# A change to a kernel

A Trainium2 kernel in raw Bass. Each change is traced through the code before it is run; then its result is given, and at the end why.

## The inputs

The reference program's inputs, by name, type and shape:

~~~text
x: float32 [4, 256, 256]
ctx_1024: float32 [4, 256, 128]
g_xattn: float32 [1]
g_ffn: float32 [1]
L0_xattn_in_proj_w: float32 [256, 128]
L0_xattn_conv_w: float32 [256, 4]
L0_xattn_conv_b: float32 [256]
L0_xattn_x_proj_w: float32 [40, 256]
L0_xattn_dt_proj_w: float32 [256, 8]
L0_xattn_dt_proj_b: float32 [256]
L0_xattn_A_log: float32 [256, 16]
L0_xattn_D: float32 [256]
L0_ffn_gate_w: float32 [256, 8]
L0_ffn_gate_b: float32 [8]
L0_ffn_expert_w: float32 [8, 256, 256]
L0_ffn_expert_b: float32 [8, 256]
~~~

## The kernel

This version passes the check below. Parts that the changes do not touch are left out, as marked.

~~~python
from contextlib import ExitStack
import concourse.bass as bass
from concourse import mybir
F32 = mybir.dt.float32
BF16 = mybir.dt.bfloat16
U32 = mybir.dt.uint32
ALU = mybir.AluOpType
ACT = mybir.ActivationFunctionType
P = 128
NB = 4
L = 256
DC = 4
DI = 256
DM = 128
NS = 16
DR = 8
NE = 8
H = DI // P
STRIP = 32
NJ = P // STRIP
GC = P // NS
NK = STRIP // GC
SB = H * NK
STEPS = NB * SB
NT = L // P
XD = DR + 2 * P
BANK = 512
JB = BANK // L
NU = NJ // JB
PARTS = 3
EPS = 1e-5
RESET = 1.0e30
A_LEAST = 1e-27
PAIR = 2
UNITS = NT * NE
RING = 4
SUM_LAG = 2
COLS = {}
_at = 0
for _name, _n in (("conv_w", H * DC), ("conv_b", H), ("dt_b", H), ("a_log", H * NK * NJ), ("d", H), ("g", 2),
# ... lines 41 to 43 left out
NCOLS = _at
PREPARE = (("dt_lo", -13), ("b_rep", -13), ("c_rep", -12), ("dt0", -12), ("dt1", -11), ("soft", -10), ("delta", -9),
# ... lines 46 to 48 left out
FINISH = (("gate", 2), ("residual", 3), ("normalize", 5), ("choose", 6))
UNITS_FROM = 7
UNITS_PER_STEP = 3
def schedule():
    at = [[] for _ in range(STEPS + 1)]
    for b in range(1, NB):
        for name, step in PREPARE_1 if b == 1 else PREPARE:
            at[(0 if b == 1 else SB * b) + step].append((name, b))
    for b in range(NB - 1):
        for name, step in FINISH:
            at[min(SB * (b + 1) + step, STEPS)].append((name, b))
    left = []
    for b in range(NB - 1):
        step = SB * (b + 1) + UNITS_FROM
        for unit in range(UNITS):
            here = [("expert", b, unit)] + [("combine", b, unit // NE)] * (unit % NE == NE - 1)
            if step < STEPS:
                at[step] += here
                step += unit % UNITS_PER_STEP == UNITS_PER_STEP - 1
            else:
                left += here
    b = NB - 1
    tail = at[STEPS]
    tail.append(("gate", b))
    for name, ahead in (("residual", 3), ("normalize", 4), ("choose", 4)):
        tail += left[:ahead] + [(name, b)]
        left = left[ahead:]
    tail += left
    for unit in range(UNITS):
        tail += [("expert", b, unit)] + [("combine", b, unit // NE)] * (unit % NE == NE - 1)
    return at
SCHEDULE = schedule()
def flamingo_block(nc, ctxt, inpt, xpt, dtwt, vecs, ident_in, pick_in, gather_in, x_in, ew_in, eb_in, out):
    es = ExitStack()
    with es:
        def sb(name, shape, dt=F32):
            return es.enter_context(nc.sbuf_tensor(name, shape, dt))
        def pb(name, shape):
            return es.enter_context(nc.psum_tensor(name, shape, F32))
        def sem(name):
            return es.enter_context(nc.semaphore(name))
        turn = nc.dram_tensor("turn", (NB, PARTS * 2 * H, P, L), BF16).ap()
# ... lines 91 to 95 left out
        ident = sb("ident", [P, P])
        spread = sb("spread", [PARTS * STRIP, NK, P], BF16)
        gather = sb("gather", [P, NK, STRIP])
        xs = sb("xs", [P, NB, H, L])
        ew = sb("ew", [P, 2, NE * DI])
        eb = sb("eb", [P, NE * DI // P])
        a_exp = sb("a_exp", [P, H * NK * NJ])
        a_neg = sb("a_neg", [P, H * NK * NJ])
        tanh_g = sb("tanh_g", [P, 2])
        half_tanh = sb("half_tanh", [P, 1])
        gate_z = sb("gate_z", [P, NB, H, L])
        stats = sb("stats", [P, NB * H, 6])
        moments = sb("moments", [P, NB * H, 2])
        var_eps = sb("var_eps", [P, NB * H])
# ... lines 110 to 115 left out
        conv = sb("conv", [P, H, NB * L])
# ... lines 117 to 125 left out
        sp_fix = sb("sp_fix", [P, H, L])
        vals = sb("vals", [P, 2, H, L])
        vals_rest = sb("vals_rest", [P, 2, H, L])
        parts = sb("parts", [P, PARTS, 2, H, L], BF16)
        stack = sb("stack", [PARTS * STRIP, 2, 2, H * NJ, L], BF16)
        dbu = sb("dbu", [P, 3, BANK])
        state = sb("state", [P, RING, NJ * L])
# ... lines 133 to 135 left out
        x1 = sb("x1", [P, NB, NT, DI])
# ... lines 137 to 147 left out
        mask1 = sb("mask1", [P, NT, NE])
        mask = sb("mask", [P, NB, NT, NE])
        relus = sb("relus", [P, 2, NE * DI])
        res = sb("res", [P, NB, NT, DI])
        delta_ps = pb("delta_ps", [P, 3, BANK])
        du_ps = pb("du_ps", [P, 2, BANK])
        y_ps = pb("y_ps", [P, H, L])
        work = pb("work", [P, 2, BANK])
        ld_ctx = [sem(f"ld_ctx{q}") for q in range(NB // PAIR)]
        ld_w, ld_xp, ld_vec, ld_sel, ld_x = sem("ld_w"), sem("ld_xp"), sem("ld_vec"), sem("ld_sel"), sem("ld_x")
        ld_eb, ld_ew, eb_moved = sem("ld_eb"), sem("ld_ew"), sem("eb_moved")
        turned_out, turned_in, stored = sem("turned_out"), sem("turned_in"), sem("stored")
        ones_made, eb_split = sem("ones_made"), sem("eb_split")
        z_vars, z_rstd, z_bias, z_gated = sem("z_vars"), sem("z_rstd"), sem("z_bias"), sem("z_gated")
        tanh_done, a_exped, a_made = sem("tanh_done"), sem("a_exped"), sem("a_made")
        in_ready, tap_done, conv_done, u_done = sem("in_ready"), sem("tap_done"), sem("conv_done"), sem("u_done")
        sp_abs_done, sp_exped, sp_lned = sem("sp_abs_done"), sem("sp_exped"), sem("sp_lned")
        vals_done, high_done, rest_done, mid_done, low_done = (
            sem("vals_done"), sem("high_done"), sem("rest_done"), sem("mid_done"), sem("low_done"))
        work_ready = sem("work_ready")
        work_free = [sem(f"work_free{s}") for s in range(2)]
        delta_ready, du_ready, dbu_done, da_ready = (
            sem("delta_ready"), sem("du_ready"), sem("dbu_done"), sem("da_ready"))
        scanned, scaled, summed, y_read = sem("scanned"), sem("scaled"), sem("summed"), sem("y_read")
        yz_done, x1_vars, x1_rstd, xn_done = sem("yz_done"), sem("x1_vars"), sem("x1_rstd"), sem("xn_done")
        masks_done, relu_done, res_done = sem("masks_done"), sem("relu_done"), sem("res_done")
        dve_step = sem("dve_step")
        def in_bank(q, h):
            return (delta_ps[:, 0, :], delta_ps[:, 1, :], du_ps[:, 0, :], du_ps[:, 1, :])[q * H + h]
        def v(name, i=None):
            s = vec[:, COLS[name]]
            return s if i is None else s[:, i:i + 1]
# ... lines 180 to 182 left out
        def enlist(*item):
            order[item] = len(order)
        for task in all_tasks:
# ... lines 186 to 196 left out
            elif kind == "expert":
                enlist(*task)
        def open_slot(pe, *item):
            k = order[item]
            if k >= 2:
                pe.wait_ge(work_free[k % 2], k // 2)
            return work[:, k % 2, 0:L]
        def await_slot(eng, *item):
            eng.wait_ge(work_ready, order[item] + 1)
            return work[:, order[item] % 2, 0:L]
        def await_read(eng, *item):
            k = order[item]
            eng.wait_ge(work_free[k % 2], k // 2 + 1)
        def free_of(*item):
            return work_free[order[item] % 2]
        block = es.enter_context(nc.Block())
        @block.sync
        def _(sp):
            sp.dma_start(w_in[:], inpt).then_inc(ld_w, 16)
            for q in range(NB // PAIR):
                cols = slice(q * PAIR * L, (q + 1) * PAIR * L)
                sp.dma_start(ctx[:, cols], ctxt[:, cols]).then_inc(ld_ctx[q], 16)
            sp.dma_start(w_xp[:], xpt).then_inc(ld_xp, 16)
            sp.dma_start(w_dt[:], dtwt).then_inc(ld_xp, 16)
            sp.dma_start(spread[:], pick_in).then_inc(ld_sel, 16)
            sp.dma_start(gather[:], gather_in).then_inc(ld_sel, 16)
            sp.dma_start(ident[:], ident_in).then_inc(ld_sel, 16)
            def turn_parts(b):
                sp.wait_ge(high_done, b + 1)
                sp.wait_ge(mid_done, b + 1)
                sp.wait_ge(low_done, b + 1)
                sp.dma_start(turn[b].rearrange("a p l -> p a l"),
                             parts[:].rearrange("p a v h l -> p (a v h) l")).then_inc(turned_out, 16)
                sp.wait_ge(turned_out, 16 * (b + 1))
                if b >= 2:
                    sp.wait_ge(delta_ready, NU * SB * (b - 1))
                    sp.wait_ge(du_ready, NU * SB * (b - 1))
                for part in range(PARTS):
                    source = turn[b, part * 2 * H:(part + 1) * 2 * H].rearrange("vh (j c) l -> c (vh j) l", c=STRIP)
                    sp.dma_start(stack[part * STRIP:(part + 1) * STRIP, b % 2].rearrange("c v n l -> c (v n) l"),
                                 source).then_inc(turned_in, 16)
            def store(b, t):
                sp.wait_ge(res_done, b * NT + t + 1)
                sp.dma_start(out[b, t * P:(t + 1) * P, :], res[:, b, t, :]).then_inc(stored, 16)
            turn_parts(0)
            sp.dma_start(ew[:], ew_in).then_inc(ld_ew, 16)
            sp.wait_ge(eb_split, 5)
            for part in range(PARTS):
                sp.dma_start(eb_rows[part:part + 1, :], ebp[:, part, :]).then_inc(eb_moved, 16)
            for tasks in SCHEDULE:
                for task in tasks:
                    if task[0] == "low":
                        turn_parts(task[1])
                    if task[0] == "combine":
                        store(task[1], task[2])
            sp.wait_ge(turned_in, 16 * NB * PARTS)
            sp.wait_ge(stored, 16 * NB * NT)
        @block.gpsimd
        def _(pool):
            nc.gpsimd.memset(ones[:], 1.0).then_inc(ones_made, 1)
            pool.wait_ge(ld_eb, 16)
            nc.gpsimd.tensor_copy(ebp[:, 0, :], eb[:]).then_inc(eb_split, 1)
            pool.wait_ge(eb_split, 1)
            nc.gpsimd.tensor_tensor(eb_rest[:], eb[:], ebp[:, 0, :], ALU.subtract).then_inc(eb_split, 1)
            pool.wait_ge(eb_split, 2)
            nc.gpsimd.tensor_copy(ebp[:, 1, :], eb_rest[:]).then_inc(eb_split, 1)
            pool.wait_ge(eb_split, 3)
            nc.gpsimd.tensor_tensor(eb[:], eb_rest[:], ebp[:, 1, :], ALU.subtract).then_inc(eb_split, 1)
            pool.wait_ge(eb_split, 4)
            nc.gpsimd.tensor_copy(ebp[:, 2, :], eb[:]).then_inc(eb_split, 1)
            pool.wait_ge(ld_vec, 16)
            pool.wait_ge(z_vars, 1)
            nc.gpsimd.tensor_tensor(rstd[:], var_eps[:], v("power"), ALU.pow).then_inc(z_rstd, 1)
            def rest(b):
                pool.wait_ge(high_done, b + 1)
                if b:
                    pool.wait_ge(mid_done, b)
                nc.gpsimd.tensor_tensor(vals_rest[:], vals[:], parts[:, 0], ALU.subtract).then_inc(rest_done, 1)
            def low(b):
                pool.wait_ge(mid_done, b + 1)
                if b:
                    pool.wait_ge(turned_out, 16 * b)
                nc.gpsimd.tensor_tensor(parts[:, 2], vals_rest[:], parts[:, 1], ALU.subtract).then_inc(low_done, 1)
            def power(b):
                pool.wait_ge(x1_vars, b + 1)
                nc.gpsimd.tensor_tensor(rstd2[:, b, :], var_eps2[:, b, :], v("power")[:, 0:NT],
                                        ALU.pow).then_inc(x1_rstd, 1)
            run = {"rest": rest, "low": low, "residual": power}
            rest(0)
            low(0)
            for i in range(STEPS):
                b = i // SB
                pool.wait_ge(scanned, NU * (i + 1))
                if i >= RING:
                    pool.wait_ge(summed, i - RING + 1)
                c_wide = c_rep[:, b % 3, :].rearrange("p (a l) -> p a l", a=1).broadcast_to([P, NJ, L])
                nc.gpsimd.tensor_tensor(scaled_state[:, i % RING], state[:, i % RING, :].rearrange("p (j l) -> p j l", j=NJ),
                                        c_wide, ALU.mult).then_inc(scaled, 1)
                for task in SCHEDULE[i]:
                    if task[0] in run:
                        run[task[0]](*task[1:])
            for task in SCHEDULE[STEPS]:
                if task[0] in run:
                    run[task[0]](*task[1:])
        @block.scalar
        def _(act):
            act.dma_start(vec[:], vecs).then_inc(ld_vec, 16)
            act.dma_start(xs[:], x_in.rearrange("b (h p) l -> p (b h) l", p=P)).then_inc(ld_x, 16)
            act.dma_start(eb[:], eb_in).then_inc(ld_eb, 16)
            act.wait_ge(ld_vec, 16)
            nc.scalar.activation(tanh_g[:], v("g"), ACT.Tanh).then_inc(tanh_done, 1)
            for q in range(NB // PAIR):
                cols = slice(q * PAIR * L, (q + 1) * PAIR * L)
                for h in range(H):
                    act.wait_ge(in_ready, H * q + h + 1)
                    nc.scalar.activation(conv[:, h, cols], in_bank(q, h),
                                         ACT.Identity, bias=v("conv_b", h),
                                         scale=v("conv_w", h * DC + DC - 1)).then_inc(tap_done, 1)
                for h in range(H):
                    act.wait_ge(conv_done, H * q + h + 1)
                    nc.scalar.activation(u[:, q * PAIR:(q + 1) * PAIR, h, :],
                                         conv[:, h, cols].rearrange("p (b l) -> p b l", b=PAIR),
                                         ACT.Silu).then_inc(u_done, 1)
            act.wait_ge(z_bias, 1)
            for b in range(NB):
                for h in range(H):
                    t = b * H + h
                    nc.scalar.activation(gate_z[:, b, h, :], xs[:, b, h, :], ACT.Silu, scale=rstd[:, t:t + 1],
                                         bias=neg_mean_rstd[:, t:t + 1]).then_inc(z_gated, 1)
            nc.scalar.preload_act_table_set("natural_log_exp_and_others")
            nc.scalar.activation(a_exp[:], v("a_log"), ACT.Exp).then_inc(a_exped, 1)
            def copy_rep(name, rep, b):
                if b >= 3:
                    act.wait_ge(dbu_done, NU * SB * (b - 2))
                    act.wait_ge(scaled, SB * (b - 2))
                ps = await_slot(act, name, b)
                nc.scalar.activation(rep[:, b % 3, :], ps, ACT.Copy).then_inc(free_of(name, b), 1)
            def soften(h, b):
                ps = await_slot(act, f"dt{h}", b)
                if b:
                    act.wait_ge(vals_done, b)
                nc.scalar.activation(sp_abs[:, h, :], ps, ACT.Abs, bias=v("dt_b", h)).then_inc(sp_abs_done, 1)
                nc.scalar.activation(sp_relu[:, h, :], ps, ACT.Relu, bias=v("dt_b", h)).then_inc(
                    free_of(f"dt{h}", b), 1)
            def soft(b):
                act.wait_ge(sp_abs_done, H * (b + 1))
                nc.scalar.activation(sp_exp[:], sp_abs[:], ACT.Exp, scale=-1.0).then_inc(sp_exped, 1)
                act.wait_ge(sp_exped, b + 1)
                nc.scalar.activation(sp_ln[:], sp_exp[:], ACT.Ln, bias=1.0).then_inc(sp_lned, 1)
            def high(b):
                act.wait_ge(vals_done, b + 1)
                if b:
                    act.wait_ge(turned_out, 16 * b)
                nc.scalar.activation(parts[:, 0], vals[:], ACT.Copy).then_inc(high_done, 1)
            def mid(b):
                act.wait_ge(rest_done, b + 1)
                nc.scalar.activation(parts[:, 1], vals_rest[:], ACT.Copy).then_inc(mid_done, 1)
            def copy_xnt(b):
                for t in range(NT):
                    ps = await_slot(act, "xt", b, t)
                    nc.scalar.activation(xnt[:, b, t], ps.rearrange("p (k c) -> p k c", k=2), ACT.Copy).then_inc(
                        free_of("xt", b, t), 1)
            def expert(b, unit):
                tile, e = b * NT + unit // NE, unit % NE
                if e == 0:
                    act.wait_ge(masks_done, b + 1)
                    if tile >= 2:
                        act.wait_ge(res_done, tile - 1)
                ps = await_slot(act, "expert", b, unit)
                nc.scalar.activation(relus[:, tile % 2, e * DI:(e + 1) * DI], ps, ACT.Relu,
                                     scale=mask[:, b, unit // NE, e:e + 1]).then_inc(free_of("expert", b, unit), 1)
            run = {"b_rep": lambda b: copy_rep("b_rep", b_rep, b), "c_rep": lambda b: copy_rep("c_rep", c_rep, b),
                   "dt0": lambda b: soften(0, b), "dt1": lambda b: soften(1, b), "soft": soft, "high": high,
                   "mid": mid, "normalize": copy_xnt, "expert": expert}
            for name in ("b_rep", "c_rep", "dt0", "dt1", "soft", "high", "mid"):
                run[name](0)
            act.wait_ge(a_made, 1)
            for i in range(STEPS):
                for m in range(NU * i, NU * i + NU):
                    act.wait_ge(delta_ready, m + 1)
                    for j in range(JB):
                        at = m % (NU * SB) * JB + j
                        strip = delta_ps[:, m % 3, j * L:(j + 1) * L]
                        ins = nc.scalar.activation(strip, strip, ACT.Exp, scale=a_neg[:, at:at + 1])
                    ins.then_inc(da_ready, 1)
                for task in SCHEDULE[i]:
                    if task[0] in run:
# ... lines 384 to 388 left out
        def _(dve):
            steps = [0]
            def link(ins):
                steps[0] += 1
                ins.then_inc(dve_step, 1)
                dve.wait_ge(dve_step, steps[0])
            dve.wait_ge(ld_x, 16)
            for t in range(NB * H):
                last = nc.vector.bn_stats(stats[:, t, :], xs[:, t // H, t % H, :])
            link(last)
            for t in range(NB * H):
                last = nc.vector.bn_aggr(moments[:, t, :], stats[:, t, :])
            link(last)
            nc.vector.tensor_scalar(var_eps[:], moments[:, :, 1], EPS, None, ALU.add).then_inc(z_vars, 1)
            def convolve(q):
                cols = slice(q * PAIR * L, (q + 1) * PAIR * L)
                step_of = [0] * H
                for lag in range(1, DC):
                    for h in range(H):
                        ps = in_bank(q, h).rearrange("p (b l) -> p b l", b=PAIR)
                        acc = conv[:, h, cols].rearrange("p (b l) -> p b l", b=PAIR)
                        if lag == 1:
                            dve.wait_ge(tap_done, H * q + h + 1)
                        else:
                            dve.wait_ge(dve_step, step_of[h])
                        ins = nc.vector.scalar_tensor_tensor(
                            out=acc[:, :, lag:], in0=ps[:, :, :L - lag], scalar=v("conv_w", h * DC + DC - 1 - lag),
                            in1=acc[:, :, lag:], op0=ALU.mult, op1=ALU.add)
                        if lag < DC - 1:
                            steps[0] += 1
                            step_of[h] = steps[0]
                            ins.then_inc(dve_step, 1)
                        else:
                            ins.then_inc(conv_done, 1)
            for q in range(NB // PAIR):
                convolve(q)
            dve.wait_ge(z_rstd, 1)
            nc.vector.scalar_tensor_tensor(out=neg_mean_rstd[:], in0=moments[:, :, 0], scalar=-1.0, in1=rstd[:],
                                           op0=ALU.mult, op1=ALU.mult).then_inc(z_bias, 1)
            dve.wait_ge(a_exped, 1)
            nc.vector.tensor_scalar(a_neg[:], a_exp[:], A_LEAST, -1.0, ALU.max, ALU.mult).then_inc(a_made, 1)
            dve.wait_ge(tanh_done, 1)
            link(nc.vector.tensor_scalar(half_tanh[:], tanh_g[:, 1:2], 0.5, None, ALU.mult))
            def copy_dt_lo(b):
                ps = await_slot(dve, "dt_lo", b)
                nc.vector.tensor_copy(dt_lo[:, b % 2, :], ps[0:DR, :]).then_inc(free_of("dt_lo", b), 1)
            def delta(b):
                dve.wait_ge(sp_exped, b + 1)
                link(nc.vector.tensor_scalar(sp_rest[:], sp_exp[:], 1.0, -1.0, ALU.add, ALU.add))
                link(nc.vector.tensor_tensor(sp_fix[:], sp_exp[:], sp_rest[:], ALU.subtract))
                dve.wait_ge(sp_lned, b + 1)
                link(nc.vector.tensor_tensor(sp_rest[:], sp_ln[:], sp_fix[:], ALU.add))
                if b:
                    dve.wait_ge(rest_done, b)
                link(nc.vector.tensor_tensor(vals[:, 0], sp_relu[:], sp_rest[:], ALU.add))
                dve.wait_ge(u_done, H * (b // PAIR + 1))
                link(nc.vector.tensor_tensor(vals[:, 1], vals[:, 0], u[:, b], ALU.mult))
                nc.vector.memset(vals[:, 0, :, 0:1], RESET).then_inc(vals_done, 1)
            def make_dbu(m):
                b = m // (NU * SB)
                dve.wait_ge(du_ready, m + 1)
                if m % (NU * SB) == 0:
                    await_read(dve, "b_rep", b)
                if m >= 3:
                    dve.wait_ge(scanned, m - 2)
                b_wide = b_rep[:, b % 3, :].rearrange("p (a l) -> p a l", a=1).broadcast_to([P, JB, L])
                nc.vector.tensor_tensor(dbu[:, m % 3, :].rearrange("p (j l) -> p j l", j=JB),
                                        du_ps[:, m % 2, :].rearrange("p (j l) -> p j l", j=JB), b_wide,
                                        ALU.mult).then_inc(dbu_done, 1)
            def scan(m):
                dve.wait_ge(dbu_done, m + 1)
                dve.wait_ge(da_ready, m + 1)
                if m % NU == 0 and m >= NU * RING:
                    dve.wait_ge(scaled, m // NU - RING + 1)
                cols = slice(m % NU * BANK, (m % NU + 1) * BANK)
                nc.vector.tensor_tensor_scan(state[:, m // NU % RING, cols], delta_ps[:, m % 3, :], dbu[:, m % 3, :],
                                             0.0, ALU.mult, ALU.add).then_inc(scanned, 1)
            def gate(b):
                dve.wait_ge(summed, (b + 1) * SB)
                for h in range(H):
                    ins = nc.vector.scalar_tensor_tensor(out=yd[:, h, :], in0=u[:, b, h, :], scalar=v("d", h),
                                                         in1=y_ps[:, h, :], op0=ALU.mult, op1=ALU.add)
                ins.then_inc(y_read, 1)
                dve.wait_ge(y_read, b + 1)
                dve.wait_ge(z_gated, H * (b + 1))
                nc.vector.tensor_tensor(yz[:], yd[:], gate_z[:, b], ALU.mult).then_inc(yz_done, 1)
            def residual(b):
# ... lines 476 to 486 left out
                link(last)
                nc.vector.tensor_scalar(var_eps2[:, b, :], moments2[:, b, :, 1], EPS, None, ALU.add).then_inc(
                    x1_vars, 1)
            def normalize(b):
                dve.wait_ge(x1_rstd, b + 1)
                for t in range(NT):
                    if b:
                        await_read(dve, "xt", b - 1, t)
                    nc.vector.tensor_scalar(xn[:, t, :], x1[:, b, t, :], moments2[:, b, t, 0:1], rstd2[:, b, t:t + 1],
                                            ALU.subtract, ALU.mult).then_inc(xn_done, 1)
            def choose(b):
                ps = await_slot(dve, "logits", b)
                gate_b = v("gate_b").rearrange("p (a e) -> p a e", a=1).broadcast_to([P, NT, NE])
                nc.vector.tensor_tensor(logits[:], ps[:, 0:NT * NE].rearrange("p (t e) -> p t e", t=NT), gate_b,
                                        ALU.add).then_inc(free_of("logits", b), 1)
                await_read(dve, "logits", b)
                for t in range(NT):
                    last = nc.vector.max(top[:, t, :], logits[:, t, :])
# ... lines 505 to 512 left out
                                                   ALU.is_equal)
                link(last)
                nc.vector.tensor_tensor(mask[:, b], mask0[:], mask1[:], ALU.add).then_inc(masks_done, 1)
            def combine(b, t):
                s = (b * NT + t) % 2
                for e in (NE - 2, NE - 1):
                    await_read(dve, "expert", b, t * NE + e)
                width = NE * DI // 2
                while width >= DI:
                    link(nc.vector.tensor_tensor(relus[:, s, 0:width], relus[:, s, 0:width],
                                                 relus[:, s, width:2 * width], ALU.add))
                    width //= 2
                nc.vector.scalar_tensor_tensor(out=res[:, b, t, :], in0=relus[:, s, 0:DI], scalar=half_tanh[:, 0:1],
                                               in1=x1[:, b, t, :], op0=ALU.mult, op1=ALU.add).then_inc(res_done, 1)
            run = {"dt_lo": copy_dt_lo, "delta": delta, "gate": gate, "residual": residual, "normalize": normalize,
                   "choose": choose, "combine": combine}
            copy_dt_lo(0)
            delta(0)
            make_dbu(0)
# ... lines 532 to 543 left out
        def _(pe):
            pe.wait_ge(ld_w, 16)
            for q in range(NB // PAIR):
                pe.wait_ge(ld_ctx[q], 16)
                for h in range(H):
                    nc.tensor.matmul(in_bank(q, h), w_in[:, h * P:(h + 1) * P],
                                     ctx[:, q * PAIR * L:(q + 1) * PAIR * L], start=True,
                                     stop=True).then_inc(in_ready, 1)
            def project_u(name, cols, b):
                pe.wait_ge(u_done, H * (b // PAIR + 1))
                ps = open_slot(pe, name, b)
                for h in range(H):
                    ins = nc.tensor.matmul(ps[0:cols.stop - cols.start, :], w_xp[:, h, cols], u[:, b, h, :],
                                           start=(h == 0), stop=(h == H - 1))
                ins.then_inc(work_ready, 1)
            def project_dt(h, b):
                await_read(pe, "dt_lo", b)
                ps = open_slot(pe, f"dt{h}", b)
                nc.tensor.matmul(ps, w_dt[:, h * P:(h + 1) * P], dt_lo[:, b % 2, :], start=True,
                                 stop=True).then_inc(work_ready, 1)
            def spread_unit(m):
                b, s = divmod(m // NU, SB)
                h, k = divmod(s, NK)
                strips = slice(h * NJ + m % NU * JB, h * NJ + (m % NU + 1) * JB)
                if m == 0:
                    pe.wait_ge(ld_sel, 48)
                    pe.wait_ge(conv_done, H * NB // PAIR)
                if m % (NU * SB) == 0:
                    pe.wait_ge(turned_in, 16 * PARTS * (b + 1))
                if m >= 2:
                    pe.wait_ge(dbu_done, m - 1)
                nc.tensor.matmul(du_ps[:, m % 2, :], spread[:, k, :], stack[:, b % 2, 1, strips, :], start=True,
                                 stop=True).then_inc(du_ready, 1)
                if m >= 3:
                    pe.wait_ge(scanned, m - 2)
                nc.tensor.matmul(delta_ps[:, m % 3, :], spread[:, k, :], stack[:, b % 2, 0, strips, :],
                                 start=True, stop=True).then_inc(delta_ready, 1)
            def sum_states(i):
                b, s = divmod(i, SB)
                h, k = divmod(s, NK)
                pe.wait_ge(scaled, i + 1)
                if s == 0 and b:
                    pe.wait_ge(y_read, b)
                for j in range(NJ):
                    ins = nc.tensor.matmul(y_ps[j * STRIP:(j + 1) * STRIP, h, :], gather[:, k, :],
                                           scaled_state[:, i % RING, j, :], start=(k == 0), stop=(k == NK - 1))
                ins.then_inc(summed, 1)
            def turn_y(b):
                pe.wait_ge(yz_done, b + 1)
                for t in range(NT):
                    ps = open_slot(pe, "yt", b, t)
                    for h in range(H):
                        ins = nc.tensor.transpose(ps[:, h * P:(h + 1) * P], yz[:, h, t * P:(t + 1) * P], ident[:])
                    ins.then_inc(work_ready, 1)
            def turn_xn(b):
                for t in range(NT):
                    pe.wait_ge(xn_done, b * NT + t + 1)
                    ps = open_slot(pe, "xt", b, t)
                    for k in range(2):
                        ins = nc.tensor.transpose(ps[:, k * P:(k + 1) * P], xn[:, t, k * P:(k + 1) * P], ident[:])
                    ins.then_inc(work_ready, 1)
            def choose(b):
                for t in range(NT):
                    await_read(pe, "xt", b, t)
                ps = open_slot(pe, "logits", b)
                gate_w = v("gate_w").rearrange("p (k e) -> p k e", k=2)
                for t in range(NT):
                    for k in range(2):
                        ins = nc.tensor.matmul(ps[:, t * NE:(t + 1) * NE], xnt[:, b, t, k, :], gate_w[:, k, :],
                                               start=(k == 0), stop=(k == 1))
                ins.then_inc(work_ready, 1)
            def expert(b, unit):
                t, e = divmod(unit, NE)
                cols = slice(e * DI, (e + 1) * DI)
                if b == 0 and unit == 0:
                    pe.wait_ge(ld_ew, 16)
                    pe.wait_ge(eb_moved, 16 * PARTS)
                    pe.wait_ge(ones_made, 1)
                ps = open_slot(pe, "expert", b, unit)
                nc.tensor.matmul(ps, ones[:], eb_rows[:, cols], start=True, stop=False)
                for k in range(2):
                    ins = nc.tensor.matmul(ps, xnt[:, b, t, k, :], ew[:, k, cols], start=False, stop=(k == 1))
                ins.then_inc(work_ready, 1)
# ... lines 627 to 650 left out
def kernel(x, ctx_1024, g_xattn, g_ffn, L0_xattn_in_proj_w, L0_xattn_conv_w, L0_xattn_conv_b, L0_xattn_x_proj_w,
# ... lines 652 to 657 left out
    def halves(a):
        a = np.asarray(a).reshape(H, P, -1)
        return a.transpose(1, 0, 2).reshape(P, -1)
    def rows(a):
        return np.broadcast_to(np.asarray(a).reshape(1, -1), (P, np.asarray(a).size))
    a_log = np.asarray(L0_xattn_A_log).reshape(H, NJ, NK, GC, NS).transpose(3, 4, 0, 2, 1).reshape(P, H * NK * NJ)
    vecs = np.concatenate([
        halves(L0_xattn_conv_w), halves(L0_xattn_conv_b), halves(L0_xattn_dt_proj_b), a_log, halves(L0_xattn_D),
        rows(g_xattn), rows(g_ffn), rows(L0_ffn_gate_b), halves(L0_ffn_gate_w),
        rows(np.arange(NE, dtype=np.float32)), rows(np.full(NB * H, -0.5, np.float32))], axis=1)
    choice = np.zeros((STRIP, NK, GC, NS), np.float32)
# ... lines 669 to 671 left out
    choice = choice.reshape(STRIP, NK, P)
    xp = np.asarray(L0_xattn_x_proj_w)
    xp = np.concatenate([xp[:DR], np.tile(xp[DR:DR + NS], (GC, 1)), np.tile(xp[DR + NS:], (GC, 1))], axis=0)
    arrays = {
# ... lines 676 to 680 left out
        "ident_in": np.eye(P, dtype=np.float32),
        "pick_in": np.tile(choice, (PARTS, 1, 1)).astype(ml_dtypes.bfloat16),
        "gather_in": choice.transpose(2, 1, 0),
        "x_in": np.asarray(x),
        "ew_in": np.asarray(L0_ffn_expert_w).reshape(NE, 2, P, DI).transpose(2, 1, 0, 3).reshape(P, 2, NE * DI),
        "eb_in": np.asarray(L0_ffn_expert_b).reshape(P, NE * DI // P),
    }
    arrays = {k: np.ascontiguousarray(a) for k, a in arrays.items()}
    nc = bacc.Bacc("TRN2", target_bir_lowering=False, num_devices=1)
    aps = {k: nc.dram_tensor(k, a.shape, mybir.dt.from_np(a.dtype), kind="ExternalInput").ap()
           for k, a in arrays.items()}
    out = nc.dram_tensor("out", (NB, L, DI), F32, kind="ExternalOutput").ap()
# ... lines 693 to 695 left out
~~~

## The check

Each version is built for the chip and then run in the instruction-level simulator with its race detector on. The run must end, and the outputs must be finite and agree with the reference within bounds. A version can fail by a data race, a semaphore race, a deadlock, NaN or inf, wrong values, a read of memory that it has not written, or a refusal by the build. The simulator fills memory that was never written with NaN and refuses most reads of bytes that still belong to an earlier tile.

## Change 1, to the kernel above

~~~diff
--- before.py
+++ after.py
@@ -34,6 +34,7 @@
 PAIR = 2
 UNITS = NT * NE
 RING = 4
+DIRECT = 3
 SUM_LAG = 2
 COLS = {}
 _at = 0
@@ -49,6 +50,9 @@
 FINISH = (("gate", 2), ("residual", 3), ("normalize", 5), ("choose", 6))
 UNITS_FROM = 7
 UNITS_PER_STEP = 3
+def extra(b, unit):
+    tile, e = divmod(unit, NE)
+    return {NE // 2 - 1: [("fold", b, tile)], NE - 1: [("combine", b, tile)]}.get(e, [])
 def schedule():
     at = [[] for _ in range(STEPS + 1)]
     for b in range(1, NB):
@@ -61,7 +65,7 @@
     for b in range(NB - 1):
         step = SB * (b + 1) + UNITS_FROM
         for unit in range(UNITS):
-            here = [("expert", b, unit)] + [("combine", b, unit // NE)] * (unit % NE == NE - 1)
+            here = [("expert", b, unit)] + extra(b, unit)
             if step < STEPS:
                 at[step] += here
                 step += unit % UNITS_PER_STEP == UNITS_PER_STEP - 1
@@ -75,10 +79,10 @@
         left = left[ahead:]
     tail += left
     for unit in range(UNITS):
-        tail += [("expert", b, unit)] + [("combine", b, unit // NE)] * (unit % NE == NE - 1)
+        tail += [("expert", b, unit)] + extra(b, unit)
     return at
 SCHEDULE = schedule()
-def flamingo_block(nc, ctxt, inpt, xpt, dtwt, vecs, ident_in, pick_in, gather_in, x_in, ew_in, eb_in, out):
+def flamingo_block(nc, ctxt, inpt, xpt, dtwt, vecs, ident_in, pick_in, gather_in, direct_in, x_in, ew_in, eb_in, out):
     es = ExitStack()
     with es:
         def sb(name, shape, dt=F32):
@@ -96,6 +100,7 @@
         ident = sb("ident", [P, P])
         spread = sb("spread", [PARTS * STRIP, NK, P], BF16)
         gather = sb("gather", [P, NK, STRIP])
+        direct = sb("direct", [P, DIRECT, NJ, P])
         xs = sb("xs", [P, NB, H, L])
         ew = sb("ew", [P, 2, NE * DI])
         eb = sb("eb", [P, NE * DI // P])
@@ -126,7 +131,7 @@
         sp_fix = sb("sp_fix", [P, H, L])
         vals = sb("vals", [P, 2, H, L])
         vals_rest = sb("vals_rest", [P, 2, H, L])
-        parts = sb("parts", [P, PARTS, 2, H, L], BF16)
+        parts = sb("parts", [P, 2, PARTS, 2, H, L], BF16)
         stack = sb("stack", [PARTS * STRIP, 2, 2, H * NJ, L], BF16)
         dbu = sb("dbu", [P, 3, BANK])
         state = sb("state", [P, RING, NJ * L])
@@ -148,13 +153,13 @@
         mask1 = sb("mask1", [P, NT, NE])
         mask = sb("mask", [P, NB, NT, NE])
         relus = sb("relus", [P, 2, NE * DI])
-        res = sb("res", [P, NB, NT, DI])
         delta_ps = pb("delta_ps", [P, 3, BANK])
         du_ps = pb("du_ps", [P, 2, BANK])
         y_ps = pb("y_ps", [P, H, L])
         work = pb("work", [P, 2, BANK])
         ld_ctx = [sem(f"ld_ctx{q}") for q in range(NB // PAIR)]
         ld_w, ld_xp, ld_vec, ld_sel, ld_x = sem("ld_w"), sem("ld_xp"), sem("ld_vec"), sem("ld_sel"), sem("ld_x")
+        ld_direct = sem("ld_direct")
         ld_eb, ld_ew, eb_moved = sem("ld_eb"), sem("ld_ew"), sem("eb_moved")
         turned_out, turned_in, stored = sem("turned_out"), sem("turned_in"), sem("stored")
         ones_made, eb_split = sem("ones_made"), sem("eb_split")
@@ -170,7 +175,7 @@
             sem("delta_ready"), sem("du_ready"), sem("dbu_done"), sem("da_ready"))
         scanned, scaled, summed, y_read = sem("scanned"), sem("scaled"), sem("summed"), sem("y_read")
         yz_done, x1_vars, x1_rstd, xn_done = sem("yz_done"), sem("x1_vars"), sem("x1_rstd"), sem("xn_done")
-        masks_done, relu_done, res_done = sem("masks_done"), sem("relu_done"), sem("res_done")
+        masks_done, folded, res_done = sem("masks_done"), sem("folded"), sem("res_done")
         dve_step = sem("dve_step")
         def in_bank(q, h):
             return (delta_ps[:, 0, :], delta_ps[:, 1, :], du_ps[:, 0, :], du_ps[:, 1, :])[q * H + h]
@@ -209,6 +214,12 @@
             eng.wait_ge(work_free[k % 2], k // 2 + 1)
         def free_of(*item):
             return work_free[order[item] % 2]
+        def fold(eng, alu, b, t):
+            s = (b * NT + t) % 2
+            for e in (NE // 2 - 2, NE // 2 - 1):
+                await_read(eng, "expert", b, t * NE + e)
+            alu.tensor_tensor(relus[:, s, 0:2 * DI], relus[:, s, 0:2 * DI], relus[:, s, 2 * DI:4 * DI],
+                              ALU.add).then_inc(folded, 1)
         block = es.enter_context(nc.Block())
         @block.sync
         def _(sp):
@@ -220,13 +231,14 @@
             sp.dma_start(w_dt[:], dtwt).then_inc(ld_xp, 16)
             sp.dma_start(spread[:], pick_in).then_inc(ld_sel, 16)
             sp.dma_start(gather[:], gather_in).then_inc(ld_sel, 16)
+            sp.dma_start(direct[:], direct_in).then_inc(ld_direct, 16)
             sp.dma_start(ident[:], ident_in).then_inc(ld_sel, 16)
             def turn_parts(b):
                 sp.wait_ge(high_done, b + 1)
                 sp.wait_ge(mid_done, b + 1)
                 sp.wait_ge(low_done, b + 1)
                 sp.dma_start(turn[b].rearrange("a p l -> p a l"),
-                             parts[:].rearrange("p a v h l -> p (a v h) l")).then_inc(turned_out, 16)
+                             parts[:, b % 2].rearrange("p a v h l -> p (a v h) l")).then_inc(turned_out, 16)
                 sp.wait_ge(turned_out, 16 * (b + 1))
                 if b >= 2:
                     sp.wait_ge(delta_ready, NU * SB * (b - 1))
@@ -237,7 +249,7 @@
                                  source).then_inc(turned_in, 16)
             def store(b, t):
                 sp.wait_ge(res_done, b * NT + t + 1)
-                sp.dma_start(out[b, t * P:(t + 1) * P, :], res[:, b, t, :]).then_inc(stored, 16)
+                sp.dma_start(out[b, t * P:(t + 1) * P, :], x1[:, b, t, :]).then_inc(stored, 16)
             turn_parts(0)
             sp.dma_start(ew[:], ew_in).then_inc(ld_ew, 16)
             sp.wait_ge(eb_split, 5)
@@ -271,17 +283,18 @@
                 pool.wait_ge(high_done, b + 1)
                 if b:
                     pool.wait_ge(mid_done, b)
-                nc.gpsimd.tensor_tensor(vals_rest[:], vals[:], parts[:, 0], ALU.subtract).then_inc(rest_done, 1)
+                nc.gpsimd.tensor_tensor(vals_rest[:], vals[:], parts[:, b % 2, 0], ALU.subtract).then_inc(rest_done, 1)
             def low(b):
                 pool.wait_ge(mid_done, b + 1)
-                if b:
-                    pool.wait_ge(turned_out, 16 * b)
-                nc.gpsimd.tensor_tensor(parts[:, 2], vals_rest[:], parts[:, 1], ALU.subtract).then_inc(low_done, 1)
+                nc.gpsimd.tensor_tensor(parts[:, b % 2, 2], vals_rest[:], parts[:, b % 2, 1], ALU.subtract).then_inc(low_done, 1)
             def power(b):
                 pool.wait_ge(x1_vars, b + 1)
                 nc.gpsimd.tensor_tensor(rstd2[:, b, :], var_eps2[:, b, :], v("power")[:, 0:NT],
                                         ALU.pow).then_inc(x1_rstd, 1)
-            run = {"rest": rest, "low": low, "residual": power}
+            def fold_here(b, t):
+                if b < NB - 1:
+                    fold(pool, nc.gpsimd, b, t)
+            run = {"rest": rest, "low": low, "residual": power, "fold": fold_here}
             rest(0)
             low(0)
             for i in range(STEPS):
@@ -305,24 +318,25 @@
             act.dma_start(eb[:], eb_in).then_inc(ld_eb, 16)
             act.wait_ge(ld_vec, 16)
             nc.scalar.activation(tanh_g[:], v("g"), ACT.Tanh).then_inc(tanh_done, 1)
-            for q in range(NB // PAIR):
+            def activate_u(q):
                 cols = slice(q * PAIR * L, (q + 1) * PAIR * L)
                 for h in range(H):
                     act.wait_ge(in_ready, H * q + h + 1)
-                    nc.scalar.activation(conv[:, h, cols], in_bank(q, h),
-                                         ACT.Identity, bias=v("conv_b", h),
+                    nc.scalar.activation(conv[:, h, cols], in_bank(q, h), ACT.Identity, bias=v("conv_b", h),
                                          scale=v("conv_w", h * DC + DC - 1)).then_inc(tap_done, 1)
                 for h in range(H):
                     act.wait_ge(conv_done, H * q + h + 1)
                     nc.scalar.activation(u[:, q * PAIR:(q + 1) * PAIR, h, :],
                                          conv[:, h, cols].rearrange("p (b l) -> p b l", b=PAIR),
                                          ACT.Silu).then_inc(u_done, 1)
+            activate_u(0)
             act.wait_ge(z_bias, 1)
             for b in range(NB):
                 for h in range(H):
                     t = b * H + h
                     nc.scalar.activation(gate_z[:, b, h, :], xs[:, b, h, :], ACT.Silu, scale=rstd[:, t:t + 1],
                                          bias=neg_mean_rstd[:, t:t + 1]).then_inc(z_gated, 1)
+            activate_u(1)
             nc.scalar.preload_act_table_set("natural_log_exp_and_others")
             nc.scalar.activation(a_exp[:], v("a_log"), ACT.Exp).then_inc(a_exped, 1)
             def copy_rep(name, rep, b):
@@ -345,12 +359,12 @@
                 nc.scalar.activation(sp_ln[:], sp_exp[:], ACT.Ln, bias=1.0).then_inc(sp_lned, 1)
             def high(b):
                 act.wait_ge(vals_done, b + 1)
-                if b:
-                    act.wait_ge(turned_out, 16 * b)
-                nc.scalar.activation(parts[:, 0], vals[:], ACT.Copy).then_inc(high_done, 1)
+                if b >= 2:
+                    act.wait_ge(turned_out, 16 * (b - 1))
+                nc.scalar.activation(parts[:, b % 2, 0], vals[:], ACT.Copy).then_inc(high_done, 1)
             def mid(b):
                 act.wait_ge(rest_done, b + 1)
-                nc.scalar.activation(parts[:, 1], vals_rest[:], ACT.Copy).then_inc(mid_done, 1)
+                nc.scalar.activation(parts[:, b % 2, 1], vals_rest[:], ACT.Copy).then_inc(mid_done, 1)
             def copy_xnt(b):
                 for t in range(NT):
                     ps = await_slot(act, "xt", b, t)
@@ -392,14 +406,6 @@
                 steps[0] += 1
                 ins.then_inc(dve_step, 1)
                 dve.wait_ge(dve_step, steps[0])
-            dve.wait_ge(ld_x, 16)
-            for t in range(NB * H):
-                last = nc.vector.bn_stats(stats[:, t, :], xs[:, t // H, t % H, :])
-            link(last)
-            for t in range(NB * H):
-                last = nc.vector.bn_aggr(moments[:, t, :], stats[:, t, :])
-            link(last)
-            nc.vector.tensor_scalar(var_eps[:], moments[:, :, 1], EPS, None, ALU.add).then_inc(z_vars, 1)
             def convolve(q):
                 cols = slice(q * PAIR * L, (q + 1) * PAIR * L)
                 step_of = [0] * H
@@ -420,11 +426,19 @@
                             ins.then_inc(dve_step, 1)
                         else:
                             ins.then_inc(conv_done, 1)
-            for q in range(NB // PAIR):
-                convolve(q)
+            convolve(0)
+            dve.wait_ge(ld_x, 16)
+            for t in range(NB * H):
+                last = nc.vector.bn_stats(stats[:, t, :], xs[:, t // H, t % H, :])
+            link(last)
+            for t in range(NB * H):
+                last = nc.vector.bn_aggr(moments[:, t, :], stats[:, t, :])
+            link(last)
+            nc.vector.tensor_scalar(var_eps[:], moments[:, :, 1], EPS, None, ALU.add).then_inc(z_vars, 1)
             dve.wait_ge(z_rstd, 1)
             nc.vector.scalar_tensor_tensor(out=neg_mean_rstd[:], in0=moments[:, :, 0], scalar=-1.0, in1=rstd[:],
                                            op0=ALU.mult, op1=ALU.mult).then_inc(z_bias, 1)
+            convolve(1)
             dve.wait_ge(a_exped, 1)
             nc.vector.tensor_scalar(a_neg[:], a_exp[:], A_LEAST, -1.0, ALU.max, ALU.mult).then_inc(a_made, 1)
             dve.wait_ge(tanh_done, 1)
@@ -440,6 +454,8 @@
                 link(nc.vector.tensor_tensor(sp_rest[:], sp_ln[:], sp_fix[:], ALU.add))
                 if b:
                     dve.wait_ge(rest_done, b)
+                if b == 1:
+                    dve.wait_ge(delta_ready, NU * DIRECT)
                 link(nc.vector.tensor_tensor(vals[:, 0], sp_relu[:], sp_rest[:], ALU.add))
                 dve.wait_ge(u_done, H * (b // PAIR + 1))
                 link(nc.vector.tensor_tensor(vals[:, 1], vals[:, 0], u[:, b], ALU.mult))
@@ -513,19 +529,24 @@
                                                    ALU.is_equal)
                 link(last)
                 nc.vector.tensor_tensor(mask[:, b], mask0[:], mask1[:], ALU.add).then_inc(masks_done, 1)
+            def fold_here(b, t):
+                if b == NB - 1:
+                    fold(dve, nc.vector, b, t)
             def combine(b, t):
                 s = (b * NT + t) % 2
                 for e in (NE - 2, NE - 1):
                     await_read(dve, "expert", b, t * NE + e)
-                width = NE * DI // 2
-                while width >= DI:
-                    link(nc.vector.tensor_tensor(relus[:, s, 0:width], relus[:, s, 0:width],
-                                                 relus[:, s, width:2 * width], ALU.add))
-                    width //= 2
-                nc.vector.scalar_tensor_tensor(out=res[:, b, t, :], in0=relus[:, s, 0:DI], scalar=half_tanh[:, 0:1],
+                link(nc.vector.tensor_tensor(relus[:, s, 4 * DI:6 * DI], relus[:, s, 4 * DI:6 * DI],
+                                             relus[:, s, 6 * DI:8 * DI], ALU.add))
+                dve.wait_ge(folded, b * NT + t + 1)
+                link(nc.vector.tensor_tensor(relus[:, s, 0:2 * DI], relus[:, s, 0:2 * DI],
+                                             relus[:, s, 4 * DI:6 * DI], ALU.add))
+                link(nc.vector.tensor_tensor(relus[:, s, 0:DI], relus[:, s, 0:DI], relus[:, s, DI:2 * DI], ALU.add))
+                nc.vector.scalar_tensor_tensor(out=x1[:, b, t, :], in0=relus[:, s, 0:DI], scalar=half_tanh[:, 0:1],
                                                in1=x1[:, b, t, :], op0=ALU.mult, op1=ALU.add).then_inc(res_done, 1)
             run = {"dt_lo": copy_dt_lo, "delta": delta, "gate": gate, "residual": residual, "normalize": normalize,
-                   "choose": choose, "combine": combine}
+                   "choose": choose, "fold": fold_here,
+                   "combine": combine}
             copy_dt_lo(0)
             delta(0)
             make_dbu(0)
@@ -561,23 +582,33 @@
                 ps = open_slot(pe, f"dt{h}", b)
                 nc.tensor.matmul(ps, w_dt[:, h * P:(h + 1) * P], dt_lo[:, b % 2, :], start=True,
                                  stop=True).then_inc(work_ready, 1)
-            def spread_unit(m):
+            def spread_into(m, bank, which):
                 b, s = divmod(m // NU, SB)
                 h, k = divmod(s, NK)
-                strips = slice(h * NJ + m % NU * JB, h * NJ + (m % NU + 1) * JB)
+                j = m % NU * JB
+                if m >= NU * DIRECT:
+                    return nc.tensor.matmul(bank, spread[:, k, :], stack[:, b % 2, which, h * NJ + j:h * NJ + j + JB, :],
+                                            start=True, stop=True)
+                for n in range(JB):
+                    ins = nc.tensor.matmul(bank[:, n * L:(n + 1) * L], direct[:, k, j + n, :], vals[:, which, h, :],
+                                           start=True, stop=True)
+                return ins
+            def spread_unit(m):
+                b = m // (NU * SB)
                 if m == 0:
+                    pe.wait_ge(ld_direct, 16)
+                    pe.wait_ge(conv_done, H * NB // PAIR)
+                    pe.wait_ge(vals_done, 1)
+                if m == NU * DIRECT:
                     pe.wait_ge(ld_sel, 48)
-                    pe.wait_ge(conv_done, H * NB // PAIR)
-                if m % (NU * SB) == 0:
+                if m == (NU * SB * b if b else NU * DIRECT):
                     pe.wait_ge(turned_in, 16 * PARTS * (b + 1))
                 if m >= 2:
                     pe.wait_ge(dbu_done, m - 1)
-                nc.tensor.matmul(du_ps[:, m % 2, :], spread[:, k, :], stack[:, b % 2, 1, strips, :], start=True,
-                                 stop=True).then_inc(du_ready, 1)
+                spread_into(m, du_ps[:, m % 2, :], 1).then_inc(du_ready, 1)
                 if m >= 3:
                     pe.wait_ge(scanned, m - 2)
-                nc.tensor.matmul(delta_ps[:, m % 3, :], spread[:, k, :], stack[:, b % 2, 0, strips, :],
-                                 start=True, stop=True).then_inc(delta_ready, 1)
+                spread_into(m, delta_ps[:, m % 3, :], 0).then_inc(delta_ready, 1)
             def sum_states(i):
                 b, s = divmod(i, SB)
                 h, k = divmod(s, NK)
@@ -681,6 +712,8 @@
         "ident_in": np.eye(P, dtype=np.float32),
         "pick_in": np.tile(choice, (PARTS, 1, 1)).astype(ml_dtypes.bfloat16),
         "gather_in": choice.transpose(2, 1, 0),
+        "direct_in": np.stack([np.pad(choice[:, :DIRECT], ((j * STRIP, P - (j + 1) * STRIP), (0, 0), (0, 0)))
+                               for j in range(NJ)], axis=2),
         "x_in": np.asarray(x),
         "ew_in": np.asarray(L0_ffn_expert_w).reshape(NE, 2, P, DI).transpose(2, 1, 0, 3).reshape(P, 2, NE * DI),
         "eb_in": np.asarray(L0_ffn_expert_b).reshape(P, NE * DI // P),
~~~

### Trace

1. The hunks, in diff order.
 - `DIRECT = 3`, and `extra`, which puts a `fold` task after expert 3 of each tile.
 - `schedule` uses `extra` twice, and the signature gains `direct_in`.
 - New SBUF `direct`; `parts` gets two slots; `res` is removed.
 - Semaphores: `ld_direct` is new, and `relu_done` becomes `folded`.
 - `fold` helper on `relus`; SP loads `direct`, reads `parts[:, b % 2]`, and stores from `x1`.
 - Pool: `rest` and `low` use the slot, `low` loses its `turned_out` wait, and `fold_here` handles b < 3.
 - ACT: `activate_u(0)`, then gate_z, then `activate_u(1)`; `high` waits `16 * (b - 1)` from b = 2.
 - DVE: `convolve(0)`, statistics, `convolve(1)`; `delta(1)` waits `delta_ready`; `fold_here` handles b = 3; `combine` is rewritten.
 - PE: `spread_into` reads `direct` and `vals` for early units, and the `ld_sel` and `turned_in` waits move.
 - Host: the `direct_in` array.

2. Constants. NJ = 4, GC = 8, NK = 4, SB = 8, STEPS = 32, JB = 2, NU = 2. So NU * DIRECT = 6: units 0 to 5 are steps 0 to 2, with h = 0 and k = 0, 1, 2. `direct` has three k entries, so k never exceeds it.

3. Space. `direct` adds 3·4·128·4 = 6144 bytes per partition, `parts` adds 6144, and `res` gives back 8192. Net growth is 4096 bytes. Several declarations are left out, so the total cannot be formed.

4. Does the direct matmul compute the same numbers? `np.pad` puts `choice[c, k, p]` at row j·32 + c, and `axis=2` gives (128, 3, 4, 128), the shape of `direct`. The old source, `"vh (j c) l -> c (vh j) l"`, maps partition j·32 + c to strip j in the same way. Off-strip rows multiply finite values by zero; RESET = 1e30 is finite, so 0·1e30 is 0. Stationary is 128×128 and moving 128×256, fp32. The values agree.

5. Two `start=True` matmuls write halves of one bank. Does the second destroy the first? The Trainium skill's page on PSUM says that such a matmul clears written bits, not data. Neither half is accumulated afterwards. Together the halves cover all 512 columns before the `then_inc` on the second. The page on TensorE states that matmuls complete in program order, so one increment on the last suffices.

6. Who writes `vals` before PE reads it? `delta(0)` links both writes, and the memset increments `vals_done`; PE has `pe.wait_ge(vals_done, 1)`. `ld_direct` has one DMA and a wait for 16. The in_bank reads are covered by `conv_done` at 4.

7. Who may overwrite `vals`? `delta(1)` waits `delta_ready` for 6, so units 0 to 5 have finished, both their du and delta matmuls. Could that wait deadlock DVE? `spread_unit(5)` needs `dbu_done` 4 and `scanned` 3. Those come from DVE work through step 1. The b = 1 schedule table is left out; a delta at step 0 would block, while one from step 1 onward does not. No printed line puts it at step 0, and the task order (dt_lo, dt0, dt1, soft, delta) makes that unlikely.

8. Moved waits on PE. At m = 6, b = 0, the test `m == (NU * SB * b if b else NU * DIRECT)` holds and waits for `turned_in` 48. At m = 16 it waits for 96, and at m = 32 for 144. The m = 6 wait for `ld_sel` 48 covers `spread`. `gather`, however, is read by `sum_states(0)`, and this wait used to precede it at m = 0. With SUM_LAG = 2, the sum runs late. If PE issues step 3's units before `sum_states(0)`, the wait covers it; if not, this wait does not. The PE loop is left out, so no fault is shown. `ident` is first used by `turn_y(0)`, after `yz_done` for batch 0, which needs all eight steps and so unit 6. Covered.

9. `parts` slots. `high(2)` writes slot 0, last read by the DMA of batch 0, and waits `turned_out` for 16. `high(3)` waits for 32. SP waits out each DMA before issuing the next, so no other DMA's increments can fill the count. `mid` follows through `rest_done`, and `low` follows through `mid_done`. The removed `low` wait is implied.

10. The removed wait also ordered `low(b-1)` before `rest(b)`, which rewrites `vals_rest`. Is that lost? Both run on Pool, each core on its own partitions. For b = 1, Pool past step 3 has waited `scanned` 8, which needs unit 6, `turned_in`, `turned_out` and so `low_done` 1. For later batches, `scanned`, `turned_in` and `turned_out` give similar chains. `rest(1)` stands behind soft, `delta(1)` and `high(1)`; its exact step is left out. No race is shown.

11. Front reorder. ACT: two taps, two Silus for q = 0, then `z_bias`. DVE runs `convolve(0)`, then `ld_x`, statistics, `z_vars`; Pool makes `z_rstd`; DVE makes `z_bias`. ACT then issues the gate_z activations and the q = 1 taps that `convolve(1)` awaits. No cycle. `dve_step` is still counted in program order: `convolve(0)` uses 1 to 4, the links 5 and 6. `conv_w` is ordered by `tap_done`, behind ACT's `ld_vec` wait. `var_eps` still follows the linked `moments`.

12. `fold` on tile (b, t) adds experts 2, 3 into 0, 1. It awaits both reads; ACT is FIFO, so experts 0 and 1 are written too. Operands are SBUF, legal for Pool. Meanwhile ACT writes columns from 4·DI up, and `combine` first adds 6–8·DI into 4–6·DI, disjoint from the fold. It then waits `folded` for b·NT + t + 1. The sum over eight experts is complete: 0,1 hold 0–3; 4,5 hold 4–7; then 2·DI and DI.

13. Two engines increment `folded`: is a wait ambiguous? Pool supplies values 1 to 6. The schedule places all `left` tasks of b = 2 before the units of b = 3, so DVE passes `combine(2, 1)`, waiting for 6, before it issues its own fold and makes 7. The increments are ordered, and so is the read of the folded data.

14. Can Pool's fold deadlock? Fold in step i needs ACT's expert in step i, which needs PE's expert in step i. PE's lagged sum needs `scaled` of an earlier step, done before Pool's tasks at i. Expert 0 needs `res_done` of tile − 2, a combine scheduled earlier, whose fold is earlier on Pool. The slot reuse of `relus` is protected by that same wait. Tail folds run in Pool's final loop over `SCHEDULE[STEPS]`, and `fold` matches no printed `enlist` branch.

15. `x1` in place: does a later reader see the gated sum? `normalize(b)` read it earlier, and its output reached PE, ACT and the masks before the combine. The store waits `res_done`. `in1` and `out` are the same elements. No other printed reader follows.

16. Weighing. No certain fault stands. The riskiest new access is the PE read of `vals`, closed by `dve.wait_ge(delta_ready, NU * DIRECT)`; the residual doubt is `gather` in the unprinted PE loop. The forecast is a pass.

Verdict before the run: it passes the check (chance of passing: 80 in 100).

### Result

The version passed the check.

## Why change 1 passed

A near version failed with a data race:

~~~text
PsumBankConflict: PSUM bank conflict (core 0): PE WRITE(du_ps) and the earlier PE WRITE(du_ps) both use PSUM bank 3, partitions 0-31, and nothing orders them: the earlier instruction is PE instruction #13 and engine PE is only synchronized with PE instructions through #12. PSUM collision: two Tensor Engine matmuls from different row tiles (stationary operands at SBUF partitions 0 and 32, tiling mode 32x128) write the same PSUM bank quadrant (partitions 0-127 and 0-127) without ordering. The PE array runs different row tiles of one tiling mode concurrently; on trn2 this is NRT error 1004 (PSUM_COLLISION) at 4 or more fp32 columns per matmul and silently wrong sums at 1-2 columns.
[cut]
~~~

From that version to this one (the hunks that bear on the fault; 3 others are left out):

~~~diff
--- before.py
+++ after.py
@@ -101,5 +101,5 @@
         spread = sb("spread", [PARTS * STRIP, NK, P], BF16)
         gather = sb("gather", [P, NK, STRIP])
-        direct = sb("direct", [P, NK, P])
+        direct = sb("direct", [P, DIRECT, NJ, P])
         xs = sb("xs", [P, NB, H, L])
         ew = sb("ew", [P, 2, NE * DI])
@@ -592,6 +591,5 @@
                                             start=True, stop=True)
                 for n in range(JB):
-                    strip = slice((j + n) * STRIP, (j + n + 1) * STRIP)
-                    ins = nc.tensor.matmul(bank[:, n * L:(n + 1) * L], direct[strip, k, :], vals[strip, which, h, :],
+                    ins = nc.tensor.matmul(bank[:, n * L:(n + 1) * L], direct[:, k, j + n, :], vals[:, which, h, :],
                                            start=True, stop=True)
                 return ins
@@ -715,5 +713,6 @@
         "pick_in": np.tile(choice, (PARTS, 1, 1)).astype(ml_dtypes.bfloat16),
         "gather_in": choice.transpose(2, 1, 0),
-        "direct_in": np.tile(choice, (NJ, 1, 1)),
+        "direct_in": np.stack([np.pad(choice[:, :DIRECT], ((j * STRIP, P - (j + 1) * STRIP), (0, 0), (0, 0)))
+                               for j in range(NJ)], axis=2),
         "x_in": np.asarray(x),
         "ew_in": np.asarray(L0_ffn_expert_w).reshape(NE, 2, P, DI).transpose(2, 1, 0, 3).reshape(P, 2, NE * DI),
~~~

The place most easily broken is the pair of early matmuls in `spread_into`. For n = 0 and 1 they write the two 256-column halves of one PSUM bank, with no wait between them.

The near version fed each one 32 rows, `direct[strip, k, :]` and `vals[strip, which, h, :]`. Its message names stationary operands at SBUF partitions 0 and 32, in tiling mode 32x128, both writing `du_ps` in bank 3. These are likely the n = 0 and n = 1 matmuls of unit 0. Disjoint columns gave no protection.

The rule comes from the message and from the Trainium skill's page on PSUM: TensorE writes from different row tiles of one tiling mode into one bank and quadrant need ordering.

This version passes `direct[:, k, j + n, :]` and `vals[:, which, h, :]`, so both matmuls span all 128 partitions and are not different row tiles. Program order on TensorE then suffices. `np.pad` places `choice` in rows 32j to 32j + 31 and zeros elsewhere, so the other strips add zero; RESET is finite, so its products with zero are zero too. The host array's shape, 128 by 3 by 4 by 128, matches the new tile.

The simulator accepted this; no chip run is shown.

The trace in hindsight. Step 5 tested the deciding place, but closed it on written bits and completion order without asking about row tiles. Step 4 held the closing fact, "Stationary is 128×128", unused for that purpose. Step 16 ranked the read of `vals` as riskiest; the near run points to the shared bank.

Step 10 is false in "The removed wait also ordered low(b-1) before rest(b)". The wait removed from `low(b)` comes after `rest(b)`; that order came from the old wait in `high(b)`, `turned_out` at 16 * b, through `high_done`. Step 9 names too little for "The removed `low` wait is implied": the removed wait was for `turned_out` at 16 * b, while `high(b)` now waits only for 16 * (b - 1), from b = 2, which is what two slots of `parts` need.

Steps 7, 8 and 10 rested on left-out schedule or PE lines. The pass settles their doubts for this simulated run: `delta(1)` did not deadlock, and no race on `gather` or `vals_rest` was reported.

To carry over. When a change splits a PSUM bank between matmuls with no wait between them, check the start partition and row count of their stationary operands: different row tiles of one tiling mode in one bank and quadrant collide even on disjoint columns.
